# A change to a kernel

A Trainium2 kernel in Tile for eight cores. Each change is traced through the code before it is run; then its result is given, and at the end why.

## The inputs

From the reference program:

~~~python
kernel_name = 'mk_prb_d1_jaxref_r4_c28868'
~~~

The reference program's inputs, by name, type and shape, before any split over the cores:

~~~text
L0_attn_x: bfloat16 [4, 512, 512]
L0_attn_Wq: bfloat16 [512, 512]
L0_attn_bq: bfloat16 [512]
L0_attn_Wk: bfloat16 [512, 512]
L0_attn_bk: bfloat16 [512]
L0_attn_Wv: bfloat16 [512, 512]
L0_attn_bv: bfloat16 [512]
L0_attn_Wo: bfloat16 [512, 512]
L0_attn_bo: bfloat16 [512]
L0_ffn_gate_cp: bfloat16 [8134]
L0_ffn_up_cp: bfloat16 [8134]
L0_ffn_down_cp: bfloat16 [8134]
~~~

## The kernel

This version passes the check below.

~~~python
import numpy as np
import ml_dtypes
import concourse.bass as bass
from concourse import mybir
from concourse.libnrt import ArmIdentity, get_dma_mask_from_physical
BF = mybir.dt.bfloat16
F32 = mybir.dt.float32
I32 = mybir.dt.int32
AF = mybir.ActivationFunctionType
OP = mybir.AluOpType
ET = mybir.EngineType
AX = mybir.AxisListType
NCTRL = 8134
NB, BQ, NTAP = 52, 20, 6
KR = BQ * NTAP
XW = 1033
PADL = 8
SAFE = 60.0
GROUPS = [list(range(8))]
NARM = 128
KOFF = [0, 512, 896, 1152]
def input_shard_spec():
    return {
        "L0_attn_x": (("core_b", "hbm"), None, None),
        "L0_attn_Wq": (None, "core_a"),
        "L0_attn_Wk": (None, "core_a"),
        "L0_attn_Wv": (None, "core_a"),
        "L0_attn_Wo": ("core_a", None),
        "L0_attn_bq": ("core_a",),
        "L0_attn_bk": ("core_a",),
        "L0_attn_bv": ("core_a",),
    }
def _xq(ql):
    return (ql // 140) * 139 + ql % 140
def _spline_tables():
    n = 2048 * 512
    t = np.linspace(0.0, NCTRL - 1.0, n, dtype=np.float64)
    i = np.clip(np.floor(t).astype(np.int64), 0, NCTRL - 2)
    f = (t - i).astype(np.float32).astype(np.float64)
    f2, f3 = f * f, f * f * f
    co = np.stack([0.5 * (-f + 2 * f2 - f3), 0.5 * (2 - 5 * f2 + 3 * f3),
                   0.5 * (f + 4 * f2 - 3 * f3), 0.5 * (-f2 + f3)])
    idx = np.stack([np.clip(i + k, 0, NCTRL - 1) for k in (-1, 0, 1, 2)])
    nt = np.zeros((8, BQ, NTAP, NB, 128), np.float64)
    base = []
    ql = np.arange(1024)
    x = _xq(ql)
    pp = np.arange(128)
    for c in range(8):
        s = (1024 * c + ql)[:, None] * 128 + pp[None, :]
        ix = idx[:, s] - x[None, :, None]
        lo = int(ix.min())
        assert ix.max() - lo < NTAP, (c, lo, ix.max())
        base.append(lo)
        for k in range(4):
            np.add.at(nt, (c, (ql % BQ)[:, None], ix[k] - lo, (ql // BQ)[:, None], pp[None, :]), co[k][s])
    assert min(base) + PADL >= 0
    assert max(base) + NTAP + XW <= NCTRL + 64
    return nt.reshape(8, KR, NB * 128).astype(ml_dtypes.bfloat16), base
def _attn_tables():
    slope = 2.0 ** (-0.5 * (np.arange(16) + 1))
    out = np.zeros((8, 128, 56), np.float32)
    p = np.arange(128)
    for c in range(8):
        half = c // 4
        cf = 1.0 / 16 if half else 1.0
        for j in range(8):
            for kt in range(4):
                out[c, :, j * 4 + kt] = slope[half * 8 + j] * (kt * 128 + p - 511.0)
        for g in range(2):
            out[c, :, 32 + g] = (1.0 / np.sqrt(32.0)) / slope[g * 4 + p // 32]
        for qt in range(4):
            out[c, :, 36 + qt * 4:40 + qt * 4] = cf * (384 - 128 * qt)
        out[c, :, 52] = cf
    return out
def _shift_tables():
    out = np.zeros((8, 128, 512), np.float32)
    q = np.arange(512)
    r = np.arange(128) % 32
    for c in range(8):
        cf = 1.0 / 16 if c // 4 else 1.0
        out[c] = np.where(r[:, None] == 0, -cf * (q[None, :] - 511.0), (q[None, :] % 128) // 4 == r[:, None] - 1)
    return out.astype(ml_dtypes.bfloat16)
def _const_tables():
    out = np.zeros((128, 128 + BQ * 2 + 128 + 256 + 96), np.float32)
    out[:, 0:128] = np.eye(128)
    for r in range(KR):
        out[r, 128 + r // NTAP] = 1.0
        out[r, 128 + BQ + r // NTAP] = 0.5
    out[:, 168:296] = 1.0
    a = np.arange(128)
    r = a % 32
    out[:, 296:424] = np.where(r[:, None] == 0, 1.0, np.where(a[None, :] >= 4 * r[:, None], -30000.0, 0.0))
    out[:, 424:552] = (a[:, None] // 4 == r[None, :] - 1) & (r[None, :] > 0)
    m = np.arange(32) % 4
    own = (a[:, None] // 32 == m[None, :]).astype(np.float32)
    for g in range(2):
        out[:, 552 + 32 * g:584 + 32 * g] = own * 2.0 ** -(g * 4.0 + m + 1)
    out[:, 616:648] = own
    return out.astype(ml_dtypes.bfloat16)
def kernel(tc, ins, outs):
    nc = tc.nc
    x_d = ins["L0_attn_x"]
    wq_d, wk_d, wv_d, wo_d = (ins["L0_attn_W" + s] for s in "qkvo")
    bq_d, bk_d, bv_d, bo_d = (ins["L0_attn_b" + s] for s in "qkvo")
    cps = [ins["L0_ffn_%s_cp" % s] for s in ("gate", "up", "down")]
    out_d = outs[0].rearrange("b s d -> (b s) d")
    nt_np, base = _spline_tables()
    NTD = nc.inline_tensor(nt_np, name="spline_nt")
    ATD = nc.inline_tensor(_attn_tables(), name="attn_tab")
    STD = nc.inline_tensor(_shift_tables(), name="shift_tab")
    CTD = nc.inline_tensor(_const_tables(), name="const_tab")
    for c in range(8):
        assert (c * 65066 + 371) // 64 == base[c] + PADL
    sb = tc.sbuf_pool(name="sb", bufs=1)
    psA = tc.psum_pool(name="psA", bufs=4)
    psF = tc.psum_pool(name="psF", bufs=2)
    psC = tc.psum_pool(name="psC", bufs=2)
    dr = tc.tile_pool(name="dr", bufs=1, space=bass.MemoryType.DRAM)
    wk = tc.sbuf_pool(name="wkp", bufs=3)
    with sb as sb, psA as psA, psF as psF, psC as psC, dr as dr, wk as wkp, tc.manual_schedule():
        def bankA(name):
            return psA.tile([128, 512], F32, name=name, tag="A")
        def bankF(name):
            return psF.tile([128, 512], F32, name=name, tag="F")
        def bankC(name):
            return psC.tile([128, 512], F32, name=name, tag="C")
        cpad = dr.tile([PADL + 3 * NCTRL + 64], BF, name="cpad")
        def cpd(w):
            return dict(out=cpad[PADL + w * NCTRL:PADL + (w + 1) * NCTRL].rearrange("(a b) -> a b", a=14), in_=cps[w][:].rearrange("(a b) -> a b", a=14))
        x_sb = sb.tile([128, 4, 512], BF, name="x_sb")
        xr = x_d[0].rearrange("(t p) f -> p t f", p=128)
        nc.sync.dma_start(out=x_sb[:, 0:2, :], in_=xr[:, 0:2, :])
        nc.scalar.dma_start(out=x_sb[:, 2:4, :], in_=xr[:, 2:4, :])
        nc.sync.dma_start(**cpd(0))
        nc.scalar.dma_start(**cpd(1))
        nc.gpsimd.dma_start(**cpd(2))
        nc.gpsimd.dma_start(out=cpad[0:PADL].unsqueeze(0), in_=cps[0][0:PADL].unsqueeze(0))
        nc.gpsimd.dma_start(out=cpad[PADL + 3 * NCTRL:PADL + 3 * NCTRL + 64].unsqueeze(0), in_=cps[0][0:64].unsqueeze(0))
        ct = sb.tile([128, 648], BF, name="ct")
        nc.sync.dma_start(out=ct[:], in_=CTD[:])
        ident, rmask, rmaskh, ones = ct[:, 0:128], ct[0:KR, 128:148], ct[0:KR, 148:168], ct[:, 168:296]
        augd, mpat = ct[:, 296:424], ct[:, 424:552]
        hsq, hsk = [ct[:, 552:584], ct[:, 584:616]], ct[:, 616:648]
        pid = nc.sync.partition_id()
        wsb = {}
        for nm_, d in (("q", wq_d), ("k", wk_d), ("v", wv_d)):
            wsb[nm_] = sb.tile([128, 4, 256], BF, name="w" + nm_)
            nc.scalar.dma_start(out=wsb[nm_][:], in_=d[:].rearrange("(c p) n -> p c n", p=128))
        at = sb.tile([128, 56], F32, name="at")
        nc.sync.dma_start(out=at[:], in_=ATD[bass.ds(pid, 1), :, :].rearrange("a p f -> (a p) f"))
        bqk = sb.tile([128, 4], BF, name="bqk")
        nc.gpsimd.dma_start(out=bqk[:, 0:2], in_=bq_d[:].rearrange("(g p) -> p g", p=128))
        nc.gpsimd.dma_start(out=bqk[:, 2:4], in_=bk_d[:].rearrange("(g p) -> p g", p=128))
        cpb = sb.tile([KR, 3, XW], BF, name="cpb")
        off = nc.sync.snap((pid * 65066 + 371) // 64)
        for w in range(3):
            srcw = cpad[bass.ds(off + w * NCTRL, XW)]
            srcw = bass.AP(tensor=srcw.tensor, offset=srcw.offset, ap=[[0, BQ], [1, NTAP], [1, XW]])
            nc.sync.dma_start(out=cpb[:, w, :], in_=srcw)
        nt = sb.tile([KR, NB, 128], BF, name="nt")
        for a, b in ((0, 26), (26, 52)):
            nc.sync.dma_start(out=nt[:, a:b, :].rearrange("p a b -> p (a b)"),
                              in_=NTD[bass.ds(pid, 1), :, a * 128:b * 128].rearrange("a p f -> (a p) f"))
        bvb = sb.tile([128, 256], BF, name="bvb")
        nc.gpsimd.dma_start(out=bvb[:], in_=bv_d[:].unsqueeze(0).to_broadcast([128, 256]))
        nm = sb.tile([128, 2, 512], BF, name="nm")
        nc.sync.dma_start(out=nm[:], in_=STD[bass.ds(pid, 1), :, :].rearrange("a p f -> p a f").to_broadcast([128, 2, 512]))
        bob = sb.tile([128, 512], BF, name="bob")
        nc.sync.dma_start(out=bob[:], in_=bo_d[:].unsqueeze(0).to_broadcast([128, 512]))
        wo = sb.tile([128, 2, 512], BF, name="wo")
        nc.sync.dma_start(out=wo[:], in_=wo_d[:].rearrange("(g p) n -> p g n", p=128))
        pidv = nc.vector.partition_id()
        halfv = pidv // 4
        gu = [sb.tile([128, 4, 1024], BF, name="gu%d" % i) for i in range(2)]
        dw = sb.tile([128, 8, 512], BF, name="dw")
        rb = [sb.tile([128, 512], BF, name="rb%d" % i) for i in range(2)]
        ob = [sb.tile([128, 8, 512], BF, name="ob%d" % i) for i in range(2)]
        nc.vector.memset(ob[0][:].bitcast(F32), 0.0)
        nc.gpsimd.memset(ob[1][:].bitcast(F32), 0.0)
        wt = sb.tile([128, 512], F32, name="wt")
        nc.gpsimd.iota(wt[:], pattern=[[1, 512]], base=-511, channel_multiplier=0, allow_small_or_imprecise_dtypes=True)
        nc.gpsimd.affine_select(wt[:, 384:512], wt[:, 384:512], pattern=[[-1, 128]], compare_op=OP.is_ge, fill=-3e7, base=0, channel_multiplier=1)
        mh = sb.tile([128, 4], F32, name="mh")
        nc.gpsimd.memset(mh[:], -0.5)
        cc_cm = tc.collective(replica_groups=GROUPS, shared_outs=[gu[0][:], gu[1][:], dw[:], rb[0][:], rb[1][:], ob[0][:], ob[1][:]], sems=7)
        cc = cc_cm.__enter__()
        arms = {a.logical: a for a in (ArmIdentity(k, n=NARM) for k in range(NARM))}
        def mask(a, b):
            return get_dma_mask_from_physical(a.pa.phys, b.pa.phys)
        def bits(m):
            return bin(m).count("1")
        def send(arm, peer, dst, src, sem):
            cc.remote_dma(dst, src, remote_sem=sem, pid=peer.pa.pnc, routing_id=peer.pa.rid, dma_engine_mask=mask(arm, peer))
        st = sb.tile([128, 4, 6], F32, name="st")
        mv = sb.tile([128, 4, 2], F32, name="mv")
        ve = sb.tile([128, 4], F32, name="ve")
        rs = sb.tile([128, 4], F32, name="rs")
        xn = sb.tile([128, 4, 512], BF, name="xn")
        xnT = sb.tile([128, 4, 512], BF, name="xnT")
        for t2 in range(2):
            s = slice(2 * t2, 2 * t2 + 2)
            for t in range(2 * t2, 2 * t2 + 2):
                nc.vector.bn_stats(st[:, t, :], x_sb[:, t, :])
            for t in range(2 * t2, 2 * t2 + 2):
                nc.vector.bn_aggr(mv[:, t, :], st[:, t, :])
            nc.vector.tensor_scalar_add(ve[:, s], mv[:, s, 1], 1e-5)
            nc.gpsimd.tensor_tensor(rs[:, s], ve[:, s], mh[:, s], op=OP.pow)
            for t in range(2 * t2, 2 * t2 + 2):
                nc.vector.tensor_scalar(xn[:, t, :], x_sb[:, t, :], mv[:, t, 0:1], rs[:, t:t + 1], op0=OP.subtract, op1=OP.mult)
                tp = psF.tile([128, 4, 128], BF, name="tp", tag="F")
                for c in range(4):
                    nc.tensor.transpose(tp[:, c, :], xn[:, t, c * 128:(c + 1) * 128], ident)
                nc.scalar.copy(xnT[:, :, t * 128:(t + 1) * 128], tp[:])
        nc.gpsimd.tensor_scalar(wt[:], wt[:], at[:, 52:53], None, op0=OP.mult)
        bqf = sb.tile([128, 4], F32, name="bqf")
        nc.vector.tensor_copy(bqf[:], bqk[:])
        qT = sb.tile([128, 2, 512], BF, name="qT")
        kT = sb.tile([128, 2, 512], BF, name="kT")
        v = sb.tile([128, 4, 256], BF, name="v")
        R = sb.tile([KR, NB, 3, BQ], BF, name="R")
        wgu = sb.tile([128, 2, 2, 4, 128], BF, name="wgu")
        wd8 = sb.tile([128, 2, 4, 512], BF, name="wd8")
        M = sb.tile([128, 2, 4, 4], F32, name="M")
        Mt = sb.tile([128, 2, 4, 4, 32], BF, name="Mt")
        P = [sb.tile([128, 4, 1280], BF, name="P%d" % g) for g in range(2)]
        ctx = sb.tile([128, 2, 512], BF, name="ctx")
        def qk(g):
            pq = bankC("pq")
            for c in range(4):
                nc.tensor.matmul(pq[:], lhsT=wsb["q"][:, c, g * 128:(g + 1) * 128], rhs=xnT[:, c, :], start=c == 0, stop=c == 3)
            nc.vector.tensor_scalar(qT[:, g, :], pq[:], bqf[:, g:g + 1], at[:, 32 + g:33 + g], op0=OP.add, op1=OP.mult)
            pk = bankC("pk")
            for c in range(4):
                nc.tensor.matmul(pk[:], lhsT=wsb["k"][:, c, g * 128:(g + 1) * 128], rhs=xnT[:, c, :], start=c == 0, stop=c == 3)
            nc.scalar.activation(kT[:, g, :], pk[:], AF.Identity, bias=bqf[:, 2 + g:3 + g])
        def vv(t2):
            pv = psF.tile([128, 2, 256], F32, name="pv", tag="F")
            for tt in range(2):
                t = t2 * 2 + tt
                for c in range(4):
                    nc.tensor.matmul(pv[:, tt, :], lhsT=xnT[:, c, t * 128:(t + 1) * 128], rhs=wsb["v"][:, c, :], start=c == 0, stop=c == 3)
            nc.vector.tensor_tensor(v[:, t2 * 2:t2 * 2 + 2, :], pv[:], bvb[:].unsqueeze(1).to_broadcast([128, 2, 256]), op=OP.add)
        def masks(w):
            m = rmaskh if w == 2 else rmask
            i0 = cpb[:, w, 0:973].rearrange("p (g x) -> p g x", g=7)
            i0 = bass.AP(tensor=i0.tensor, offset=i0.offset, ap=[list(i0.ap[0]), [139, 7], [20, 7], [1, 20]])
            nc.vector.tensor_tensor(R[:, 0:49, w, :].rearrange("p (g b) q -> p g b q", g=7), i0,
                                    m.unsqueeze(1).unsqueeze(1).to_broadcast([KR, 7, 7, BQ]), op=OP.mult)
            nc.vector.tensor_tensor(R[:, 49:52, w, :], cpb[:, w, 973:1033].rearrange("p (b q) -> p b q", b=3),
                                    m.unsqueeze(1).to_broadcast([KR, 3, BQ]), op=OP.mult)
        def spline(bk):
            ps = (psF if bk % 2 else psC).tile([128, 3, 160], F32, name="ps", tag="F" if bk % 2 else "C")
            nq = 160 if bk < 6 else 64
            for b8 in range(8):
                b = bk * 8 + b8
                if b >= NB:
                    break
                m = min(BQ, nq - b8 * BQ)
                nc.tensor.matmul(ps[:, :, b8 * BQ:b8 * BQ + m], lhsT=nt[:, b, :], rhs=R[:, b, :, 0:m], start=True, stop=True)
            o0, no = bk * 40, nq // 4
            lo = o0
            while lo < o0 + no:
                hi = min(o0 + no, (lo // 128 + 1) * 128)
                nc.scalar.copy(wgu[:, lo // 128, :, :, lo % 128:lo % 128 + hi - lo],
                               ps[:, 0:2, (lo - o0) * 4:(hi - o0) * 4].rearrange("p w (o c) -> p w c o", c=4))
                lo = hi
            nh = nq // 16
            for h in range(2):
                nc.vector.tensor_copy(wd8[:, h, 0, :].rearrange("p (i o) -> p i o", i=8)[:, :, bk * 10:bk * 10 + nh],
                                      ps[:, 2, 0:nq].rearrange("p (o h i) -> p h i o", h=2, i=8)[:, h])
        def smax(g, qt):
            kw = (qt + 1) * 128
            s2 = [bankA("s2") for _ in range(4)]
            for h in range(4):
                r = slice(32 * h, 32 * h + 32)
                nc.tensor.matmul(s2[h][:, 0:kw], lhsT=qT[r, g, qt * 128:qt * 128 + 128], rhs=kT[r, g, 0:kw], start=True, stop=True)
            for h in range(4):
                junk = wkp.tile([128, 512], BF, name="junk")
                nc.vector.tensor_tensor_reduce(out=junk[:, 0:kw], in0=s2[h][:, 0:kw], in1=wt[:, 512 - kw:512], scale=1.0, scalar=-1e30,
                                               op0=OP.add, op1=OP.max, accum_out=M[:, g, qt, h:h + 1])
        def nmx(g):
            nc.vector.tensor_tensor(Mt[:, g, :, :, 0], at[:, 36:52].rearrange("p (a b) -> p a b", a=4), M[:, g], op=OP.subtract)
            tp = psA.tile([128, 4, 128], BF, name="tpm", tag="A")
            for qt in range(4):
                nc.tensor.transpose(tp[:, qt, :], Mt[:, g, qt].rearrange("p a b -> p (a b)"), ident)
            nc.vector.tensor_copy(nm[:, g, :], tp[:].rearrange("p a b -> p (a b)"))
        def sexp(g, kt):
            n = 512 - kt * 128
            s1 = [bankA("s1") for _ in range(4)]
            for h in range(4):
                r = slice(32 * h, 32 * h + 32)
                nc.tensor.matmul(s1[h][:, 0:n], lhsT=kT[r, g, kt * 128:kt * 128 + 128], rhs=qT[r, g, kt * 128:512], start=True, stop=False)
            for h in range(4):
                r = slice(32 * h, 32 * h + 32)
                nc.tensor.matmul(s1[h][:, 0:128], lhsT=augd[r, :], rhs=nm[r, g, kt * 128:kt * 128 + 128], start=False, stop=kt == 3)
            if kt < 3:
                for h in range(4):
                    r = slice(32 * h, 32 * h + 1)
                    nc.tensor.matmul(s1[h][:, 128:n], lhsT=ones[r, :], rhs=nm[r, g, kt * 128 + 128:512], start=False, stop=True, tile_position=(32 * h, 0))
            for h in range(4):
                j = g * 4 + h
                nc.scalar.activation(P[g][:, h, KOFF[kt]:KOFF[kt] + n], s1[h][:, 0:n], AF.Exp,
                                     bias=at[:, j * 4 + kt:j * 4 + kt + 1], scale=float(2.0 ** (-0.5 * (j + 1))))
            dg = P[g][:, :, KOFF[kt]:KOFF[kt] + 128]
            nc.gpsimd.affine_select(dg, dg, pattern=[[0, 4], [1, 128]], compare_op=OP.is_ge, fill=0.0, base=0, channel_multiplier=-1)
        pcl = {}
        def av(g, kt):
            n = 512 - kt * 128
            if kt == 0:
                pcl[g] = (bankC("pc"), bankC("pl"))
            pc, pl = pcl[g]
            for h in range(4):
                r = slice(32 * h, 32 * h + 32)
                nc.tensor.matmul(pc[r, kt * 128:512], lhsT=v[:, kt, (g * 4 + h) * 32:(g * 4 + h) * 32 + 32], rhs=P[g][:, h, KOFF[kt]:KOFF[kt] + n],
                                 start=kt == 0, stop=kt == 3)
            for h in range(4):
                r = slice(32 * h, 32 * h + 32)
                nc.tensor.matmul(pl[r, kt * 128:512], lhsT=ones[:, 0:32], rhs=P[g][:, h, KOFF[kt]:KOFF[kt] + n], start=kt == 0, stop=kt == 3)
        def ctxo(g):
            pc, pl = pcl[g]
            rl = wkp.tile([128, 512], F32, name="rl")
            nc.vector.reciprocal(rl[:], pl[:])
            nc.vector.tensor_tensor(ctx[:, g, 0:256], pc[:, bass.ds(256 - halfv * 256, 256)], rl[:, bass.ds(256 - halfv * 256, 256)], op=OP.mult)
            nc.vector.tensor_tensor(ctx[:, g, 256:512], pc[:, bass.ds(halfv * 256, 256)], rl[:, bass.ds(halfv * 256, 256)], op=OP.mult)
        def norms():
            sq = sb.tile([128, 2, 2, 512], BF, name="sq")
            nc.vector.tensor_tensor(sq[:, 0], qT[:], qT[:], op=OP.mult)
            nc.vector.tensor_tensor(sq[:, 1], kT[:], kT[:], op=OP.mult)
            pn = bankF("pn")
            for i in range(4):
                w, g = i // 2, i % 2
                nc.tensor.matmul(pn[32 * i:32 * i + 32, :], lhsT=hsk if w else hsq[g], rhs=sq[:, w, g, :], start=True, stop=True)
            mx = sb.tile([128, 1], BF, name="mx")
            nc.vector.reduce_max(mx[:], pn[:], axis=AX.X)
            return mx
        def flag(mx):
            pt = bankF("pt")
            nc.tensor.matmul(pt[0:1, 0:128], lhsT=mx[:], rhs=ident, start=True, stop=True)
            row = sb.tile([1, 128], F32, name="row")
            nc.vector.tensor_copy(row[:], pt[0:1, 0:128])
            bnd = sb.tile([1, 1], F32, name="bnd")
            jk = sb.tile([1, 64], F32, name="jk")
            nc.vector.tensor_tensor_reduce(out=jk[:], in0=row[:, 0:64], in1=row[:, 64:128], scale=1.0, scalar=0.0, op0=OP.mult, op1=OP.max, accum_out=bnd[:])
            fl = sb.tile([1, 1], I32, name="fl")
            nc.vector.tensor_scalar(fl[:], bnd[:], SAFE * SAFE, None, op0=OP.is_gt)
            return fl
        def true_max(fl):
            unsafe = nc.values_load(fl[0:1, 0:1], engines=(ET.PE, ET.DVE), min_val=0, max_val=1)
            with tc.If(unsafe == 1, preferred_fallthrough_block=False):
                nc.vector.tensor_copy(Mt[:].rearrange("p a b c d -> p (a b) (c d)"), mpat.unsqueeze(1).to_broadcast([128, 8, 128]))
                for g in range(2):
                    for qt in range(4):
                        smax(g, qt)
                    nmx(g)
        def sendgu(oh):
            for arm in tc.SwitchCoreId([ET.Pool], n=NARM):
                r = arm.logical % 8
                tot = 0
                for i in range(4):
                    peer = arms[arm.logical ^ i]
                    send(arm, peer, gu[oh][:, r % 4, :], wgu[:, oh].rearrange("p a b c -> p (a b c)"), cc.sems[oh])
                    tot += bits(mask(peer, arm))
                cc.wait_inc(cc.sems[oh], tot, acquire=[gu[oh][:]])
        it_sb = sb.tile([128, 8, 512], BF, name="it_sb")
        xo = sb.tile([128, 4, 512], BF, name="xo")
        xb = sb.tile([128, 2, 512], F32, name="xb")
        its = {}
        def ffn_g(it):
            oh, b = it // 4, it % 4
            pg = bankF("pg")
            for c in range(4):
                nc.tensor.matmul(pg[:], lhsT=gu[oh][:, b, c * 128:(c + 1) * 128], rhs=xo[:, c, :], start=c == 0, stop=c == 3)
            th = wkp.tile([128, 512], F32, name="th")
            nc.scalar.activation(th[:], pg[:], AF.Tanh, scale=0.5)
            sg = wkp.tile([128, 512], BF, name="sg")
            nc.vector.scalar_tensor_tensor(sg[:], th[:], 1.0, pg[:], op0=OP.add, op1=OP.mult)
            its[it] = sg
        def ffn_u(it):
            oh, b = it // 4, it % 4
            pu = bankF("pu")
            for c in range(4):
                nc.tensor.matmul(pu[:], lhsT=gu[oh][:, b, (4 + c) * 128:(5 + c) * 128], rhs=xo[:, c, :], start=c == 0, stop=c == 3)
            ub = wkp.tile([128, 512], BF, name="ub")
            nc.scalar.copy(ub[:], pu[:])
            nc.gpsimd.tensor_tensor(it_sb[:, it, :], its[it][:], ub[:], op=OP.mult)
        for w in range(3):
            masks(w)
        qk(0)
        qk(1)
        for bk in range(4):
            spline(bk)
        sendgu(0)
        mx = norms()
        for bk in range(4, 7):
            spline(bk)
        sendgu(1)
        fl = flag(mx)
        for h in range(2):
            nc.vector.tensor_copy(wd8[:, h, 1:4, :], wd8[:, h, 0, :].unsqueeze(1).to_broadcast([128, 3, 512]))
        inc = cc.remote_dma_broadcast_einops(dw[:], wd8[:].rearrange("p a b f -> p (a b) f"), remote_sem=cc.sems[2], rearrange="R p S f -> S p R f")
        cc.wait_inc(cc.sems[2], inc, acquire=[dw[:]])
        nc.vector.tensor_copy(xo[:, :, 0:256], xnT[:, :, bass.ds(256 - halfv * 256, 256)])
        nc.vector.tensor_copy(xo[:, :, 256:512], xnT[:, :, bass.ds(halfv * 256, 256)])
        vv(0)
        vv(1)
        true_max(fl)
        for i in range(8):
            sexp(i // 4, i % 4)
            ffn_g(i)
            if i:
                av((i - 1) // 4, (i - 1) % 4)
            if i == 4:
                ctxo(0)
            ffn_u(i)
        av(1, 3)
        ctxo(1)
        nc.vector.tensor_tensor(xb[:], x_sb[:, bass.ds(halfv * 2, 2), :], bob[:].unsqueeze(1).to_broadcast([128, 2, 512]), op=OP.add)
        part = sb.tile([128, 2, 512], BF, name="part")
        mine = [sb.tile([128, 512], BF, name="mine%d" % i) for i in range(2)]
        acc = [bankA("acc") for _ in range(4)]
        def down(tt):
            for k in range(8):
                oh, b = k // 4, k % 4
                ic = 2 * b + oh
                nc.tensor.matmul(acc[tt][:], lhsT=it_sb[:, k, tt * 128:(tt + 1) * 128], rhs=dw[:, :, ic * 64:(ic + 1) * 64], start=k == 0, stop=False)
        def oproj(tt):
            for g in range(2):
                nc.tensor.matmul(acc[tt][:], lhsT=ctx[:, g, tt * 128:(tt + 1) * 128], rhs=wo[:, g, :], start=False, stop=g == 1)
        def finish(tt):
            if tt < 2:
                nc.scalar.copy(part[:, tt, :], acc[tt][:])
                for arm in tc.SwitchCoreId([ET.Pool], n=NARM):
                    peer = arms[arm.logical ^ 4]
                    send(arm, peer, rb[tt][:], part[:, tt, :], cc.sems[3 + tt])
                    cc.wait_inc(cc.sems[3 + tt], bits(mask(peer, arm)), acquire=[rb[tt][:]])
            else:
                t = tt - 2
                nc.vector.tensor_tensor(xb[:, t, :], xb[:, t, :], rb[t][:], op=OP.add)
                nc.vector.tensor_tensor(mine[t][:], acc[tt][:], xb[:, t, :], op=OP.add)
                for arm in tc.SwitchCoreId([ET.Pool], n=NARM):
                    r = arm.logical % 8
                    root = arms[arm.logical - r]
                    send(arm, root, ob[t][:, (r % 4) * 2 + r // 4, :], mine[t][:], cc.sems[5 + t])
                    if r == 0:
                        cc.wait_inc(cc.sems[5 + t], sum(bits(mask(arms[arm.logical + k], root)) for k in range(8)), acquire=[ob[t][:]])
                nc.sync.dma_start(out=out_d.rearrange("(r t p) f -> p r t f", r=8, t=2)[:, :, t, :], in_=ob[t][:])
        down(0)
        down(1)
        oproj(0)
        finish(0)
        oproj(1)
        finish(1)
        for tt in (2, 3):
            down(tt)
            oproj(tt)
            finish(tt)
        cc_cm.__exit__(None, None, None)
~~~

## The check

Each version is built for the chip and then run in the instruction-level simulator with its race detector on. The run must end, and the outputs must be finite and agree with the reference within bounds. A version can fail by a data race, a semaphore race, a deadlock, NaN or inf, wrong values, a read of memory that it has not written, or a refusal by the build. The simulator fills memory that was never written with NaN and refuses most reads of bytes that still belong to an earlier tile. Tile gives a tile its slot at its first write; tiles of one tag take their slots in the order in which the code first writes them, while other ready work may be reordered; a deadlock over slots is found when the kernel is built.

## Change 1, to the kernel above

~~~diff
--- before.py
+++ after.py
@@ -128,6 +128,8 @@
         cpad = dr.tile([PADL + 3 * NCTRL + 64], BF, name="cpad")
         def cpd(w):
             return dict(out=cpad[PADL + w * NCTRL:PADL + (w + 1) * NCTRL].rearrange("(a b) -> a b", a=14), in_=cps[w][:].rearrange("(a b) -> a b", a=14))
+        warm = sb.tile([128, 512], BF, name="warm")
+        nc.vector.memset(warm[:], 0.0)
         x_sb = sb.tile([128, 4, 512], BF, name="x_sb")
         xr = x_d[0].rearrange("(t p) f -> p t f", p=128)
         nc.sync.dma_start(out=x_sb[:, 0:2, :], in_=xr[:, 0:2, :])
@@ -146,9 +148,8 @@
         wsb = {}
         for nm_, d in (("q", wq_d), ("k", wk_d), ("v", wv_d)):
             wsb[nm_] = sb.tile([128, 4, 256], BF, name="w" + nm_)
+        for nm_, d in (("q", wq_d), ("k", wk_d)):
             nc.scalar.dma_start(out=wsb[nm_][:], in_=d[:].rearrange("(c p) n -> p c n", p=128))
-        at = sb.tile([128, 56], F32, name="at")
-        nc.sync.dma_start(out=at[:], in_=ATD[bass.ds(pid, 1), :, :].rearrange("a p f -> (a p) f"))
         bqk = sb.tile([128, 4], BF, name="bqk")
         nc.gpsimd.dma_start(out=bqk[:, 0:2], in_=bq_d[:].rearrange("(g p) -> p g", p=128))
         nc.gpsimd.dma_start(out=bqk[:, 2:4], in_=bk_d[:].rearrange("(g p) -> p g", p=128))
@@ -159,32 +160,35 @@
             srcw = bass.AP(tensor=srcw.tensor, offset=srcw.offset, ap=[[0, BQ], [1, NTAP], [1, XW]])
             nc.sync.dma_start(out=cpb[:, w, :], in_=srcw)
         nt = sb.tile([KR, NB, 128], BF, name="nt")
-        for a, b in ((0, 26), (26, 52)):
+        def ntload(a, b):
             nc.sync.dma_start(out=nt[:, a:b, :].rearrange("p a b -> p (a b)"),
                               in_=NTD[bass.ds(pid, 1), :, a * 128:b * 128].rearrange("a p f -> (a p) f"))
+        ntload(0, 32)
+        at = sb.tile([128, 56], F32, name="at")
+        nc.sync.dma_start(out=at[:], in_=ATD[bass.ds(pid, 1), :, :].rearrange("a p f -> (a p) f"))
+        ntload(32, 52)
+        nc.sync.dma_start(out=wsb["v"][:], in_=wv_d[:].rearrange("(c p) n -> p c n", p=128))
+        nm = sb.tile([128, 2, 512], BF, name="nm")
+        nc.sync.dma_start(out=nm[:], in_=STD[bass.ds(pid, 1), :, :].rearrange("a p f -> p a f").to_broadcast([128, 2, 512]))
         bvb = sb.tile([128, 256], BF, name="bvb")
         nc.gpsimd.dma_start(out=bvb[:], in_=bv_d[:].unsqueeze(0).to_broadcast([128, 256]))
-        nm = sb.tile([128, 2, 512], BF, name="nm")
-        nc.sync.dma_start(out=nm[:], in_=STD[bass.ds(pid, 1), :, :].rearrange("a p f -> p a f").to_broadcast([128, 2, 512]))
         bob = sb.tile([128, 512], BF, name="bob")
         nc.sync.dma_start(out=bob[:], in_=bo_d[:].unsqueeze(0).to_broadcast([128, 512]))
         wo = sb.tile([128, 2, 512], BF, name="wo")
         nc.sync.dma_start(out=wo[:], in_=wo_d[:].rearrange("(g p) n -> p g n", p=128))
         pidv = nc.vector.partition_id()
         halfv = pidv // 4
+        def warmup(n):
+            wp = bankA("wp")
+            for _ in range(n):
+                nc.tensor.matmul(wp[:], lhsT=warm[:, 0:128], rhs=warm[:], start=True, stop=True)
         gu = [sb.tile([128, 4, 1024], BF, name="gu%d" % i) for i in range(2)]
         dw = sb.tile([128, 8, 512], BF, name="dw")
         rb = [sb.tile([128, 512], BF, name="rb%d" % i) for i in range(2)]
-        ob = [sb.tile([128, 8, 512], BF, name="ob%d" % i) for i in range(2)]
-        nc.vector.memset(ob[0][:].bitcast(F32), 0.0)
-        nc.gpsimd.memset(ob[1][:].bitcast(F32), 0.0)
-        wt = sb.tile([128, 512], F32, name="wt")
-        nc.gpsimd.iota(wt[:], pattern=[[1, 512]], base=-511, channel_multiplier=0, allow_small_or_imprecise_dtypes=True)
-        nc.gpsimd.affine_select(wt[:, 384:512], wt[:, 384:512], pattern=[[-1, 128]], compare_op=OP.is_ge, fill=-3e7, base=0, channel_multiplier=1)
+        ob = [sb.tile([128, 8, n], BF, name="ob%d" % i) for i, n in enumerate((512, 256, 256))]
         mh = sb.tile([128, 4], F32, name="mh")
         nc.gpsimd.memset(mh[:], -0.5)
-        cc_cm = tc.collective(replica_groups=GROUPS, shared_outs=[gu[0][:], gu[1][:], dw[:], rb[0][:], rb[1][:], ob[0][:], ob[1][:]], sems=7)
-        cc = cc_cm.__enter__()
+        warmup(13)
         arms = {a.logical: a for a in (ArmIdentity(k, n=NARM) for k in range(NARM))}
         def mask(a, b):
             return get_dma_mask_from_physical(a.pa.phys, b.pa.phys)
@@ -198,20 +202,27 @@
         rs = sb.tile([128, 4], F32, name="rs")
         xn = sb.tile([128, 4, 512], BF, name="xn")
         xnT = sb.tile([128, 4, 512], BF, name="xnT")
+        sl = [slice(0, 2), slice(2, 4)]
         for t2 in range(2):
-            s = slice(2 * t2, 2 * t2 + 2)
             for t in range(2 * t2, 2 * t2 + 2):
                 nc.vector.bn_stats(st[:, t, :], x_sb[:, t, :])
             for t in range(2 * t2, 2 * t2 + 2):
                 nc.vector.bn_aggr(mv[:, t, :], st[:, t, :])
-            nc.vector.tensor_scalar_add(ve[:, s], mv[:, s, 1], 1e-5)
-            nc.gpsimd.tensor_tensor(rs[:, s], ve[:, s], mh[:, s], op=OP.pow)
-            for t in range(2 * t2, 2 * t2 + 2):
-                nc.vector.tensor_scalar(xn[:, t, :], x_sb[:, t, :], mv[:, t, 0:1], rs[:, t:t + 1], op0=OP.subtract, op1=OP.mult)
-                tp = psF.tile([128, 4, 128], BF, name="tp", tag="F")
-                for c in range(4):
-                    nc.tensor.transpose(tp[:, c, :], xn[:, t, c * 128:(c + 1) * 128], ident)
-                nc.scalar.copy(xnT[:, :, t * 128:(t + 1) * 128], tp[:])
+            nc.vector.tensor_scalar_add(ve[:, sl[t2]], mv[:, sl[t2], 1], 1e-5)
+            nc.gpsimd.tensor_tensor(rs[:, sl[t2]], ve[:, sl[t2]], mh[:, sl[t2]], op=OP.pow)
+        for t in range(4):
+            nc.vector.tensor_scalar(xn[:, t, :], x_sb[:, t, :], mv[:, t, 0:1], rs[:, t:t + 1], op0=OP.subtract, op1=OP.mult)
+            tp = psF.tile([128, 4, 128], BF, name="tp", tag="F")
+            for c in range(4):
+                nc.tensor.transpose(tp[:, c, :], xn[:, t, c * 128:(c + 1) * 128], ident)
+            nc.scalar.copy(xnT[:, :, t * 128:(t + 1) * 128], tp[:])
+        for o in ob:
+            nc.gpsimd.memset(o[:].bitcast(F32), 0.0)
+        cc_cm = tc.collective(replica_groups=GROUPS, shared_outs=[gu[0][:], gu[1][:], dw[:], rb[0][:], rb[1][:]] + [o[:] for o in ob], sems=8)
+        cc = cc_cm.__enter__()
+        wt = sb.tile([128, 512], F32, name="wt")
+        nc.gpsimd.iota(wt[:], pattern=[[1, 512]], base=-511, channel_multiplier=0, allow_small_or_imprecise_dtypes=True)
+        nc.gpsimd.affine_select(wt[:, 384:512], wt[:, 384:512], pattern=[[-1, 128]], compare_op=OP.is_ge, fill=-3e7, base=0, channel_multiplier=1)
         nc.gpsimd.tensor_scalar(wt[:], wt[:], at[:, 52:53], None, op0=OP.mult)
         bqf = sb.tile([128, 4], F32, name="bqf")
         nc.vector.tensor_copy(bqf[:], bqk[:])
@@ -224,18 +235,18 @@
         M = sb.tile([128, 2, 4, 4], F32, name="M")
         Mt = sb.tile([128, 2, 4, 4, 32], BF, name="Mt")
         P = [sb.tile([128, 4, 1280], BF, name="P%d" % g) for g in range(2)]
-        ctx = sb.tile([128, 2, 512], BF, name="ctx")
+        ctx = sb.tile([128, 2, 2, 2, 128], BF, name="ctx")
         def qk(g):
-            pq = bankC("pq")
+            pq = (bankF if g else bankC)("pq")
             for c in range(4):
                 nc.tensor.matmul(pq[:], lhsT=wsb["q"][:, c, g * 128:(g + 1) * 128], rhs=xnT[:, c, :], start=c == 0, stop=c == 3)
             nc.vector.tensor_scalar(qT[:, g, :], pq[:], bqf[:, g:g + 1], at[:, 32 + g:33 + g], op0=OP.add, op1=OP.mult)
-            pk = bankC("pk")
+            pk = (bankF if g else bankC)("pk")
             for c in range(4):
                 nc.tensor.matmul(pk[:], lhsT=wsb["k"][:, c, g * 128:(g + 1) * 128], rhs=xnT[:, c, :], start=c == 0, stop=c == 3)
             nc.scalar.activation(kT[:, g, :], pk[:], AF.Identity, bias=bqf[:, 2 + g:3 + g])
         def vv(t2):
-            pv = psF.tile([128, 2, 256], F32, name="pv", tag="F")
+            pv = psC.tile([128, 2, 256], F32, name="pv", tag="C")
             for tt in range(2):
                 t = t2 * 2 + tt
                 for c in range(4):
@@ -250,7 +261,7 @@
             nc.vector.tensor_tensor(R[:, 49:52, w, :], cpb[:, w, 973:1033].rearrange("p (b q) -> p b q", b=3),
                                     m.unsqueeze(1).to_broadcast([KR, 3, BQ]), op=OP.mult)
         def spline(bk):
-            ps = (psF if bk % 2 else psC).tile([128, 3, 160], F32, name="ps", tag="F" if bk % 2 else "C")
+            ps = psA.tile([128, 3, 160], F32, name="ps", tag="A")
             nq = 160 if bk < 6 else 64
             for b8 in range(8):
                 b = bk * 8 + b8
@@ -317,12 +328,24 @@
             for h in range(4):
                 r = slice(32 * h, 32 * h + 32)
                 nc.tensor.matmul(pl[r, kt * 128:512], lhsT=ones[:, 0:32], rhs=P[g][:, h, KOFF[kt]:KOFF[kt] + n], start=kt == 0, stop=kt == 3)
-        def ctxo(g):
+        later = []
+        def drain(n):
+            for _ in range(min(n, len(later))):
+                later.pop(0)()
+        def ctxev(g):
             pc, pl = pcl[g]
-            rl = wkp.tile([128, 512], F32, name="rl")
-            nc.vector.reciprocal(rl[:], pl[:])
-            nc.vector.tensor_tensor(ctx[:, g, 0:256], pc[:, bass.ds(256 - halfv * 256, 256)], rl[:, bass.ds(256 - halfv * 256, 256)], op=OP.mult)
-            nc.vector.tensor_tensor(ctx[:, g, 256:512], pc[:, bass.ds(halfv * 256, 256)], rl[:, bass.ds(halfv * 256, 256)], op=OP.mult)
+            num = sb.tile([128, 512], F32, name="num%d" % g)
+            den = sb.tile([128, 512], F32, name="den%d" % g)
+            nc.scalar.copy(den[:], pl[:])
+            nc.scalar.copy(num[:], pc[:])
+            pcl[g] = (num, den)
+        def ctxo(g, t):
+            pc, pl = pcl[g]
+            c = slice(t * 128, (t + 1) * 128)
+            rl = wkp.tile([128, 128], F32, name="rl")
+            nc.vector.reciprocal(rl[:], pl[:, c])
+            po = 1 - halfv if t < 2 else halfv
+            nc.vector.tensor_tensor(ctx[:, g, t % 2, bass.ds(po, 1), :].rearrange("p a b -> p (a b)"), pc[:, c], rl[:], op=OP.mult)
         def norms():
             sq = sb.tile([128, 2, 2, 512], BF, name="sq")
             nc.vector.tensor_tensor(sq[:, 0], qT[:], qT[:], op=OP.mult)
@@ -362,28 +385,58 @@
                     send(arm, peer, gu[oh][:, r % 4, :], wgu[:, oh].rearrange("p a b c -> p (a b c)"), cc.sems[oh])
                     tot += bits(mask(peer, arm))
                 cc.wait_inc(cc.sems[oh], tot, acquire=[gu[oh][:]])
-        it_sb = sb.tile([128, 8, 512], BF, name="it_sb")
-        xo = sb.tile([128, 4, 512], BF, name="xo")
+        it_sb = sb.tile([128, 2, 8, 256], BF, name="it_sb")
+        xo = sb.tile([128, 4, 2, 2, 128], BF, name="xo")
         xb = sb.tile([128, 2, 512], F32, name="xb")
         its = {}
-        def ffn_g(it):
-            oh, b = it // 4, it % 4
-            pg = bankF("pg")
-            for c in range(4):
-                nc.tensor.matmul(pg[:], lhsT=gu[oh][:, b, c * 128:(c + 1) * 128], rhs=xo[:, c, :], start=c == 0, stop=c == 3)
-            th = wkp.tile([128, 512], F32, name="th")
-            nc.scalar.activation(th[:], pg[:], AF.Tanh, scale=0.5)
-            sg = wkp.tile([128, 512], BF, name="sg")
-            nc.vector.scalar_tensor_tensor(sg[:], th[:], 1.0, pg[:], op0=OP.add, op1=OP.mult)
-            its[it] = sg
-        def ffn_u(it):
-            oh, b = it // 4, it % 4
-            pu = bankF("pu")
-            for c in range(4):
-                nc.tensor.matmul(pu[:], lhsT=gu[oh][:, b, (4 + c) * 128:(5 + c) * 128], rhs=xo[:, c, :], start=c == 0, stop=c == 3)
-            ub = wkp.tile([128, 512], BF, name="ub")
-            nc.scalar.copy(ub[:], pu[:])
-            nc.gpsimd.tensor_tensor(it_sb[:, it, :], its[it][:], ub[:], op=OP.mult)
+        def ffn(i, w):
+            st_, pr = i // 4, i % 4
+            pt = psF.tile([128, 2, 256], F32, name="pgu", tag="F")
+            for j in range(2):
+                k = pr * 2 + j
+                for c in range(4):
+                    nc.tensor.matmul(pt[:, j, :], lhsT=gu[k // 4][:, k % 4, (w * 4 + c) * 128:(w * 4 + c + 1) * 128],
+                                     rhs=xo[:, c, st_].rearrange("p a b -> p (a b)"), start=c == 0, stop=c == 3)
+            if w == 0:
+                th = wkp.tile([128, 2, 256], F32, name="th")
+                nc.scalar.activation(th[:], pt[:], AF.Tanh, scale=0.5)
+                sg = wkp.tile([128, 2, 256], BF, name="sg")
+                nc.vector.scalar_tensor_tensor(sg[:], th[:], 1.0, pt[:], op0=OP.add, op1=OP.mult)
+                its[i] = sg
+            else:
+                ub = wkp.tile([128, 2, 256], BF, name="ub")
+                nc.scalar.copy(ub[:], pt[:])
+                nc.gpsimd.tensor_tensor(it_sb[:, st_, pr * 2:pr * 2 + 2, :], its[i][:], ub[:], op=OP.mult)
+        part = sb.tile([128, 2, 512], BF, name="part")
+        mine = [sb.tile([128, 512], BF, name="mine%d" % i) for i in range(2)]
+        accs = {}
+        def down(st_, po, lo=0, hi=512):
+            key = (st_, po, lo)
+            acc = accs[key] = bankA("acc")
+            ts = slice(po * 128, po * 128 + 128)
+            for k in range(8):
+                ic = 2 * (k % 4) + k // 4
+                nc.tensor.matmul(acc[:, 0:hi - lo], lhsT=it_sb[:, st_, k, ts], rhs=dw[:, lo // 64:hi // 64, ic * 64:(ic + 1) * 64], start=k == 0, stop=False)
+            for g in range(2):
+                nc.tensor.matmul(acc[:, 0:hi - lo], lhsT=ctx[:, g, st_, po, :], rhs=wo[:, g, lo:hi], start=False, stop=g == 1)
+        def sendpart(st_):
+            nc.scalar.copy(part[:, st_, :], accs[st_, 0, 0][:])
+            for arm in tc.SwitchCoreId([ET.Pool], n=NARM):
+                peer = arms[arm.logical ^ 4]
+                send(arm, peer, rb[st_][:], part[:, st_, :], cc.sems[3 + st_])
+                cc.wait_inc(cc.sems[3 + st_], bits(mask(peer, arm)), acquire=[rb[st_][:]])
+        def addpart(st_):
+            nc.vector.tensor_tensor(xb[:, st_, :], xb[:, st_, :], rb[st_][:], op=OP.add)
+        def sendout(n, st_, lo, hi):
+            nc.vector.tensor_tensor(mine[st_][:, lo:hi], accs[st_, 1, lo][:, 0:hi - lo], xb[:, st_, lo:hi], op=OP.add)
+            for arm in tc.SwitchCoreId([ET.Pool], n=NARM):
+                r = arm.logical % 8
+                root = arms[arm.logical - r]
+                send(arm, root, ob[n][:, (r % 4) * 2 + r // 4, :], mine[st_][:, lo:hi], cc.sems[5 + n])
+                if r == 0:
+                    cc.wait_inc(cc.sems[5 + n], sum(bits(mask(arms[arm.logical + k], root)) for k in range(8)), acquire=[ob[n][:]])
+            nc.sync.dma_start(out=out_d.rearrange("(r t p) f -> p r t f", r=8, t=2)[:, :, st_, lo:hi], in_=ob[n][:])
+        warmup(3)
         for w in range(3):
             masks(w)
         qk(0)
@@ -394,65 +447,57 @@
         mx = norms()
         for bk in range(4, 7):
             spline(bk)
-        sendgu(1)
         fl = flag(mx)
-        for h in range(2):
-            nc.vector.tensor_copy(wd8[:, h, 1:4, :], wd8[:, h, 0, :].unsqueeze(1).to_broadcast([128, 3, 512]))
-        inc = cc.remote_dma_broadcast_einops(dw[:], wd8[:].rearrange("p a b f -> p (a b) f"), remote_sem=cc.sems[2], rearrange="R p S f -> S p R f")
-        cc.wait_inc(cc.sems[2], inc, acquire=[dw[:]])
-        nc.vector.tensor_copy(xo[:, :, 0:256], xnT[:, :, bass.ds(256 - halfv * 256, 256)])
-        nc.vector.tensor_copy(xo[:, :, 256:512], xnT[:, :, bass.ds(halfv * 256, 256)])
+        for i, src in ((0, 1 - halfv), (1, halfv)):
+            nc.vector.tensor_copy(xo[:, :, :, i, :], xnT[:, :, bass.ds(src * 256, 256)].rearrange("p c (s t) -> p c s t", s=2))
         vv(0)
         vv(1)
+        sendgu(1)
         true_max(fl)
-        for i in range(8):
-            sexp(i // 4, i % 4)
-            ffn_g(i)
+        def dwork(h):
+            nc.vector.tensor_copy(wd8[:, h, 1:4, :], wd8[:, h, 0, :].unsqueeze(1).to_broadcast([128, 3, 512]))
+        later.extend([lambda: dwork(0), lambda: dwork(1)])
+        steps = [(g, kt) for g in range(2) for kt in range(4)]
+        for i in range(4):
+            sexp(*steps[2 * i])
+            ffn(i, 0)
+            drain(1)
             if i:
-                av((i - 1) // 4, (i - 1) % 4)
-            if i == 4:
-                ctxo(0)
-            ffn_u(i)
+                av(*steps[2 * i - 1])
+            if i == 2:
+                ctxev(0)
+                later.extend([lambda t=t: ctxo(0, t) for t in range(4)])
+            sexp(*steps[2 * i + 1])
+            drain(1)
+            ffn(i, 1)
+            av(*steps[2 * i])
+            if i == 1:
+                inc = cc.remote_dma_broadcast_einops(dw[:], wd8[:].rearrange("p a b f -> p (a b) f"), remote_sem=cc.sems[2], rearrange="R p S f -> S p R f")
+                cc.wait_inc(cc.sems[2], inc, acquire=[dw[:]])
+        ffn(4, 0)
         av(1, 3)
-        ctxo(1)
+        ctxev(1)
+        later.extend([lambda t=t: ctxo(1, t) for t in (0, 2, 1, 3)])
+        drain(2)
+        ffn(4, 1)
+        drain(2)
+        ffn(5, 0)
         nc.vector.tensor_tensor(xb[:], x_sb[:, bass.ds(halfv * 2, 2), :], bob[:].unsqueeze(1).to_broadcast([128, 2, 512]), op=OP.add)
-        part = sb.tile([128, 2, 512], BF, name="part")
-        mine = [sb.tile([128, 512], BF, name="mine%d" % i) for i in range(2)]
-        acc = [bankA("acc") for _ in range(4)]
-        def down(tt):
-            for k in range(8):
-                oh, b = k // 4, k % 4
-                ic = 2 * b + oh
-                nc.tensor.matmul(acc[tt][:], lhsT=it_sb[:, k, tt * 128:(tt + 1) * 128], rhs=dw[:, :, ic * 64:(ic + 1) * 64], start=k == 0, stop=False)
-        def oproj(tt):
-            for g in range(2):
-                nc.tensor.matmul(acc[tt][:], lhsT=ctx[:, g, tt * 128:(tt + 1) * 128], rhs=wo[:, g, :], start=False, stop=g == 1)
-        def finish(tt):
-            if tt < 2:
-                nc.scalar.copy(part[:, tt, :], acc[tt][:])
-                for arm in tc.SwitchCoreId([ET.Pool], n=NARM):
-                    peer = arms[arm.logical ^ 4]
-                    send(arm, peer, rb[tt][:], part[:, tt, :], cc.sems[3 + tt])
-                    cc.wait_inc(cc.sems[3 + tt], bits(mask(peer, arm)), acquire=[rb[tt][:]])
-            else:
-                t = tt - 2
-                nc.vector.tensor_tensor(xb[:, t, :], xb[:, t, :], rb[t][:], op=OP.add)
-                nc.vector.tensor_tensor(mine[t][:], acc[tt][:], xb[:, t, :], op=OP.add)
-                for arm in tc.SwitchCoreId([ET.Pool], n=NARM):
-                    r = arm.logical % 8
-                    root = arms[arm.logical - r]
-                    send(arm, root, ob[t][:, (r % 4) * 2 + r // 4, :], mine[t][:], cc.sems[5 + t])
-                    if r == 0:
-                        cc.wait_inc(cc.sems[5 + t], sum(bits(mask(arms[arm.logical + k], root)) for k in range(8)), acquire=[ob[t][:]])
-                nc.sync.dma_start(out=out_d.rearrange("(r t p) f -> p r t f", r=8, t=2)[:, :, t, :], in_=ob[t][:])
-        down(0)
-        down(1)
-        oproj(0)
-        finish(0)
-        oproj(1)
-        finish(1)
-        for tt in (2, 3):
-            down(tt)
-            oproj(tt)
-            finish(tt)
+        ffn(5, 1)
+        down(0, 0)
+        sendpart(0)
+        ffn(6, 0)
+        down(0, 1)
+        ffn(6, 1)
+        addpart(0)
+        sendout(0, 0, 0, 512)
+        ffn(7, 0)
+        ffn(7, 1)
+        down(1, 0)
+        sendpart(1)
+        down(1, 1, 0, 256)
+        addpart(1)
+        sendout(1, 1, 0, 256)
+        down(1, 1, 256, 512)
+        sendout(2, 1, 256, 512)
         cc_cm.__exit__(None, None, None)
~~~

### Trace

1. Hunks in order.
   - `warm` [128,512] BF is added and zeroed on Vector.
   - The `wv` load moves from the scalar queue to sync. `at` moves behind `ntload(0, 32)`, and `nm` moves too.
   - `warmup(n)` writes a tag A tile. `ob` becomes three tiles (512, 256, 256).
   - The norm prologue is split into two loops. The `ob` memsets and the collective entry come after it, with `sems=8`; `wt` follows.
   - `ctx` becomes [128,2,2,2,128]. `qk(1)` uses tag F, `vv` tag C and `spline` tag A.
   - `ctxo(g)` becomes `ctxev(g)` plus `ctxo(g, t)`, run through the list `later` by `drain(n)`.
   - `it_sb`, `xo` and the ffn are reshaped into two token halves.
   - `down` now includes the output projection. `sendpart`, `addpart` and `sendout` replace `finish`.
   - The main sequence is rewritten.

2. Loads. Does every moved tile have a writer before its readers? `wsb["v"]` is filled by the sync DMA before `vv`. `at` is loaded before `wt` is scaled and before `qk`. `ntload(0, 32)` and `ntload(32, 52)` cover all 52 blocks. `warm` is memset before `warmup(13)`. All are closed by those lines.

3. SBUF space.
   - Added: `warm` 1024 bytes, and `num`/`den` for two groups, 4 x 2048 = 8192.
   - `rl` shrinks from 2048 to 512 bytes in each of 3 slots, saving 4608.
   - `ob` is 8192 + 4096 + 4096 = 16384, as before.
   - Net growth is 4608 bytes. A sum over all tiles comes to about 191 KB (decimal), against the roughly 208 KiB the Trainium skill's SBUF page gives as usable, so the margin is wide.

4. PSUM tags: A 4, F 2 and C 2 make 8 banks. Does any tile wait on a later release?
   - Tag C: `pq`, `pk` of `qk(0)`, two `pv`, then `pc`, `pl` of group 0. The next pair is created by `av(1,0)` at the end of trip i=2. `ctxev(0)` in that same trip already copied `pl` and `pc` out, after `av(0,3)`.
   - Tag F: four `tp`, two tiles of `qk(1)`, `pn`, `pt`, then ffn tiles; each is evacuated within its own call.
   - Tag A: `wp`, seven `ps`, four `s1` per `sexp`, then five `acc`. The fifth `acc`, `down(1,1,256,512)`, takes the slot of `acc(0,0)`, freed by the copy in `sendpart(0)`.
   No cycle is found.

5. Accumulation. `ffn` opens `pt[:, 0, :]`, finishes it with c=3, and then opens `pt[:, 1, :]` in the same bank. The PSUM page of the Trainium skill says a first matmul clears the bits of the bank and not its data; chain 0 is complete by then, so nothing is lost. `vv` has the same form. `down` runs 8 matmuls and then 2, start at k==0 and stop at g==1, with no other chain in its bank.

6. Index layout. `xo[:, :, :, i, :]` has shape [128,4,2,128], and its source is split as s=2, t=128. Slot po=0 holds half `1 - halfv` and po=1 holds `halfv`. For `ctxo`, t<2 uses `po = 1 - halfv`: on a core with halfv=0, tokens 0 to 255 go to po 1, which is that core's own half. This agrees with `xo`. For `ctx` the four (t%2, po) pairs are t=0 → (0, 1-halfv), t=1 → (1, 1-halfv), t=2 → (0, halfv), t=3 → (1, halfv). All four calls are needed per group.

7. Semaphores and waits.
   - `cc.sems[5 + n]` with n=0,1,2 uses 5, 6 and 7 of 8.
   - Core 0 waits on sems[5] in `sendout(0)`. The other cores reach that send after `sendpart(0)`, and core 0 sent its part before waiting.
   - `sendpart(1)` of core 0 comes after that wait, but no core's `sendout(0)` needs it. No cycle follows.
   - The `dw` broadcast sits at the end of trip i=1.

8. The list `later`, run by hand. It starts as [dwork(0), dwork(1)].
   - i=0: the first `drain(1)` runs dwork(0), the second dwork(1). The list is empty, so `wd8` is complete before the broadcast at i=1.
   - i=1: both drains find nothing, since `min(n, len(later))` is 0.
   - i=2: the first `drain(1)` comes before `if i == 2:` and finds nothing. `ctxev(0)` then extends the list with ctxo(0,0..3). The second drain runs ctxo(0,0). Left: (0,1), (0,2), (0,3).
   - i=3: two drains run (0,1) and (0,2). Left: (0,3).
   - After `ctxev(1)`, `for t in (0, 2, 1, 3)` makes the list (0,3), (1,0), (1,2), (1,1), (1,3).
   - The first `drain(2)` runs (0,3) and (1,0). The second `drain(2)`, after `ffn(4, 1)`, runs (1,2) and (1,1).
   - Left: (1,3).

9. Is there a further drain? The lines after are `ffn(5, 0)`, the `xb` add, `ffn(5, 1)`, `down(0, 0)`, `sendpart(0)` and so on to `cc_cm.__exit__`. None calls `drain` or pops `later`. The lambda for `ctxo(1, 3)` therefore never emits its reciprocal and multiply.

10. Who else writes those bytes? `ctx` is written only in `ctxo`. It is a tile of pool `sb` under its own name, with `bufs=1`, and nothing memsets it. So `ctx[:, 1, 1, halfv, :]`, 256 bytes per partition, is never written.

11. Who reads it? `down(1, po)` has `lhsT=ctx[:, g, st_, po, :]`; for g=1, st_=1 it reads `ctx[:, 1, 1, po, :]`. On cores with halfv=0 the hole is po=0, read by `down(1, 0)`, whose result goes into `part[:, 1, :]` and to the peer. On cores with halfv=1 the hole is po=1, read by both pieces of `down(1, 1, ...)`. Every core reads its hole. `down(0, ...)` reads st_=0, which t=0 and t=2 filled for both groups, so the first half is sound.

12. Remaining places, briefly. `sendout(2, 1, 256, 512)` sends `mine[1][:, 256:512]`, 256 columns, into `ob[2]`, which is 256 wide. `dw[:, lo // 64:hi // 64, ...]` gives 4 x 64 = 256 columns for a half. The Pool multiplies in `ffn` read SBUF tiles only, so no PSUM operand reaches GpSimd. These close.

13. Weighing. The only fault found is certain on every schedule, because it arises while Python builds the program: five entries face two drains of two. The matmul with g=1 in `down(1, ...)` takes as weights bytes of `ctx` that nothing wrote. The simulator holds NaN there, so if the read itself is not reported, NaN passes into `acc`, `part` and the output. Nothing earlier was found to fail. The forecast is a read of never-written memory, with NaN as its visible consequence.

Verdict before the run: it reads memory that it has not written, or goes out of bounds (chance of passing: 3 in 100).

### Result

The version read memory that it had not written, or went out of bounds.

~~~text
concourse.bass_interp.WorkerFailure: Worker process crashed during simulation: 3 (exit code 1), 5 (exit code 1), 7 (exit code 1)
Worker 3 raised RuntimeError: Attempt to read data for sbuf tensor ctx_250 (id: 47) accessed memory that's uninitialized
(The other workers' errors are in this exception's `raised`, and on stderr.)
~~~

## Trying a fix

Steps 8 to 11 already found this fault: `ctx_250`, read by worker 3, is the tile `ctx`, and its unwritten block is that of `ctxo(1, 3)`, the entry left in `later`. The repair must run that entry before `down(1, 0)`; a third drain after `ffn(5, 1)` does.

~~~diff
--- before.py
+++ after.py
@@ -485,4 +485,5 @@
         nc.vector.tensor_tensor(xb[:], x_sb[:, bass.ds(halfv * 2, 2), :], bob[:].unsqueeze(1).to_broadcast([128, 2, 512]), op=OP.add)
         ffn(5, 1)
+        drain(1)
         down(0, 0)
         sendpart(0)
~~~

Five entries now meet drains of two, two and one, so all four blocks per group are written before `down(1, 0)`. The added call reads `den1` and `num1`, already copied out of PSUM, and adds one small `rl` tile in a rotating slot of three, so no space or bank total changes. The build had already passed. What remains is a fault in the later exchanges, such as a race or wrong values, that the stopped run did not reach. Chance of passing: 90 in 100.

The patched version passed the check.

The run confirms the cure: the omitted reciprocal and multiply are now emitted, and no second fault appeared in the simulator; the patched version was not run on a chip. The patch gives up no part of the change. It does not prove each other hunk alone. `drain(1)` fits this exact count, so one more entry in `later` would be left over again; the printed lines show no other leftover.

## Why change 1 failed

The deciding rule is in the code: a deferred write exists only if it is popped, and `later` is emptied by nothing but `drain`. Before the change there was no list. `ctxo(0)` and `ctxo(1)` were called directly, and each wrote its group's whole `ctx` ahead of `oproj`. A chip would be harmed as well: the matmul would use whatever SBUF held there, and that part of the attention result would be missing. Not run on a chip.

The trace in hindsight. Step 8 decided it, with steps 9 to 11 following the unpopped entry to its reader. Two other steps need mending, and neither bears on the verdict. Step 4's list for tag A is incomplete: `warmup(3)` makes a second `wp`, and `true_max` writes `s2` and `tpm` tiles of that tag. Step 7 reads `cc.wait_inc` as a wait that core 0 passes before `sendpart(1)`; it only declares the coming count, and what waits is the later DMA that reads `ob[0]`, so no send is held and its finding of no cycle stands. The SBUF growth of 4608 bytes also holds.

The result settles that the simulator reports the read itself, which step 13 left open beside NaN. The message lists workers 3, 5 and 7 and does not show that every core failed. Step 3's total of about 191 KB also holds when the printed tiles are added up, and the build did reach simulation.

To carry over. When a change puts writes into a list that is emitted in portions, run the pushes and pops by hand to the end. Check that each piece is popped before the first reader of what it writes, and that no needed piece is left in the list at the end.
